# GNN layer kernel: more directly gathered edge columns, a column-ordered source index loaded in two parts, and on-chip scratch buffers merged to make room

A Trainium2 kernel in raw Bass, reviewed for correctness before it was run.

## The reference

~~~python
import numpy as np
import jax
import jax.numpy as jnp
def _softmax(x, axis=-1):
    return jax.nn.softmax(x, axis=axis)
def _gelu(x):
    return jax.nn.gelu(x, approximate=True)
def _silu(x):
    return jax.nn.silu(x)
def _sigmoid(x):
    return jax.nn.sigmoid(x)
def _layernorm(x, axis=-1, eps=1e-05):
    m = jnp.mean(x, axis=axis, keepdims=True)
    v = jnp.var(x, axis=axis, keepdims=True)
    return (x - m) / jnp.sqrt(v + eps)
def _scatter_add(tgt, idx, src, axis=0):
    return tgt.at[idx].add(src)
def _segment_sum(src, seg, n):
    return jax.ops.segment_sum(src, seg, n)
kernel_name = 'mk_gnn_preln_d1_gnn_r8_e1dc40'
def setup_inputs(seed: int=0):
    np.random.seed(seed)
    _w = jnp.asarray
    def _rec_inputs():
        import jax
        import jax.numpy as jnp
        _gk = jax.random.key(seed)
        x = -0.000202 + 1 * jax.random.normal(jax.random.fold_in(_gk, 1), (12500, 128), jnp.float32)
        src = jax.random.randint(jax.random.fold_in(_gk, 2), (200000,), 0, 12500, jnp.int32)
        dst = jax.random.randint(jax.random.fold_in(_gk, 3), (200000,), 0, 12500, jnp.int32)
        _o = jnp.argsort(dst, stable=True)
        src = src[_o]
        dst = dst[_o]
        edge_attr_128 = -8.16379e-05 + 0.999858 * jax.random.normal(jax.random.fold_in(_gk, 12), (200000, 128), jnp.float32)
        edge_weight = jax.random.uniform(jax.random.fold_in(_gk, 13), (200000,), jnp.float32, 0.0, 0.999998)
        return (x, src, dst, edge_attr_128, edge_weight)
    x, src, dst, edge_attr_128, edge_weight = _rec_inputs()
    def _L0_gnn_setup():
        import jax, jax.numpy as jnp
        import numpy as np
        N_NODES = 6250
        N_EDGES = 100000
        D = 128
        EPS = 1e-12
        key = jax.random.key(seed)
        ks = jax.random.split(key, 12)
        s = 1.0 / np.sqrt(D)
        return {'node_features': jax.random.normal(ks[0], (N_NODES, D), jnp.float32), 'edge_features': jax.random.normal(ks[1], (N_EDGES, D), jnp.float32), 'src': jax.random.randint(ks[2], (N_EDGES,), 0, N_NODES, jnp.int32), 'dst': jax.random.randint(ks[3], (N_EDGES,), 0, N_NODES, jnp.int32), 'edge_weight_raw': jax.random.uniform(ks[4], (N_EDGES,), jnp.float32), 'W_pool': jax.random.normal(ks[5], (D, D), jnp.float32) * s, 'b_pool': jnp.zeros((D,), jnp.float32), 'W1_self': jax.random.normal(ks[6], (D, D), jnp.float32) * s, 'W1_neigh': jax.random.normal(ks[7], (D, D), jnp.float32) * s, 'b1': jnp.zeros((D,), jnp.float32), 'W2_self': jax.random.normal(ks[8], (D, D), jnp.float32) * s, 'W2_neigh': jax.random.normal(ks[9], (D, D), jnp.float32) * s, 'b2': jnp.zeros((D,), jnp.float32)}
    _L0_gnn_all = _L0_gnn_setup()
    _L0_gnn_in = {k: v for k, v in _L0_gnn_all.items() if k in ('W_pool', 'b_pool', 'W1_self', 'W1_neigh', 'b1', 'W2_self', 'W2_neigh', 'b2')}
    del _L0_gnn_all
    return {'x': x, 'src': src, 'dst': dst, 'edge_attr_128': edge_attr_128, 'edge_weight': edge_weight, 'L0_gnn_W_pool': _L0_gnn_in['W_pool'], 'L0_gnn_b_pool': _L0_gnn_in['b_pool'], 'L0_gnn_W1_self': _L0_gnn_in['W1_self'], 'L0_gnn_W1_neigh': _L0_gnn_in['W1_neigh'], 'L0_gnn_b1': _L0_gnn_in['b1'], 'L0_gnn_W2_self': _L0_gnn_in['W2_self'], 'L0_gnn_W2_neigh': _L0_gnn_in['W2_neigh'], 'L0_gnn_b2': _L0_gnn_in['b2']}
def reference(x, src, dst, edge_attr_128, edge_weight, L0_gnn_W_pool, L0_gnn_b_pool, L0_gnn_W1_self, L0_gnn_W1_neigh, L0_gnn_b1, L0_gnn_W2_self, L0_gnn_W2_neigh, L0_gnn_b2):
    import jax
    import jax.numpy as jnp
    def _L0_gnn_ref(node_features, edge_features, src, dst, edge_weight_raw, W_pool, b_pool, W1_self, W1_neigh, b1, W2_self, W2_neigh, b2):
        import jax, jax.numpy as jnp
        import numpy as np
        N_NODES = 6250
        N_EDGES = 100000
        D = 128
        EPS = 1e-12
        N = node_features.shape[0]
        deg = jax.ops.segment_sum(jnp.ones_like(edge_weight_raw), dst, num_segments=N)
        wsum = jax.ops.segment_sum(edge_weight_raw, dst, num_segments=N)
        w = edge_weight_raw / jnp.maximum(wsum, EPS)[dst]
        feat = jax.nn.relu(node_features @ W_pool + b_pool)
        msg = feat[src] * w[:, None]
        neigh = jax.ops.segment_max(msg, dst, num_segments=N)
        neigh = jnp.where(deg[:, None] > 0, neigh, 0.0)
        rst = node_features @ W1_self + neigh @ W1_neigh + b1
        nrm = jnp.linalg.norm(rst, axis=1, keepdims=True)
        rst = rst / jnp.maximum(nrm, EPS)
        h = jax.nn.relu(rst)
        msg2 = h[src] * w[:, None]
        neigh2 = jax.ops.segment_sum(msg2, dst, num_segments=N) / jnp.maximum(deg, 1.0)[:, None]
        out = jax.nn.relu(h @ W2_self + neigh2 @ W2_neigh + b2)
        return out
    h = jnp.maximum(_layernorm(x, axis=-1), 0.0)
    x = x + _L0_gnn_ref(h, edge_attr_128, src, dst, edge_weight, L0_gnn_W_pool, L0_gnn_b_pool, L0_gnn_W1_self, L0_gnn_W1_neigh, L0_gnn_b1, L0_gnn_W2_self, L0_gnn_W2_neigh, L0_gnn_b2)
    return x
_drawn_inputs = setup_inputs
def setup_inputs(seed=0):
    import zlib
    import numpy as np
    out = dict(_drawn_inputs(seed))
    spreads = {'L0_gnn_b_pool': (0.0, 0.8), 'L0_gnn_b1': (0.0, 0.8), 'L0_gnn_b2': (0.0, 0.1)}
    factors = {'edge_weight': 8.0, 'L0_gnn_W_pool': 8.0, 'L0_gnn_W1_neigh': 8.0, 'L0_gnn_W2_neigh': 8.0}
    for name, (base, spread) in spreads.items():
        noise = np.random.default_rng([zlib.crc32(name.encode()), seed]).standard_normal(out[name].shape)
        drawn = base * np.exp(spread * noise) if base else spread * noise
        out[name] = jnp.asarray(drawn.astype(out[name].dtype))
    for name, factor in factors.items():
        out[name] = (out[name] * factor).astype(out[name].dtype)
    return out
~~~

## The kernel before

This version passed the check below.

~~~python
from contextlib import ExitStack
import concourse.bass as bass
from concourse import mybir
P = 128
D = 128
N = 12500
E = 200000
NT = 98
NP = NT * P
TS = 1563
EP = TS * P
T = 16
NB = (TS + T - 1) // T
GT = 4
NGR = (NT + GT - 1) // GT
NG = 16
NS = 3
RW = D + 1
NRS = 3
K = 72
NGX = NGR + K // GT
XAT = {320 + 8 * i: i for i in range(K)}
SEQ = [t for t in range(TS) if t not in XAT]
AT = {t: K + n for n, t in enumerate(SEQ)}
H0 = 30
LOADS = [1, 1, 2, 4, 5, 6, 6]
NEG = -1.0e38
TINY = 1e-12
ALU = mybir.AluOpType
ACT = mybir.ActivationFunctionType
F32 = mybir.dt.float32
BF16 = mybir.dt.bfloat16
I32 = mybir.dt.int32
def tiles_of(g):
    if g >= NGR:
        return range(NGR * GT + (g - NGR) * GT, NGR * GT + (g - NGR + 1) * GT)
    return range(g * GT, min(g * GT + GT, NT))
def steps_of(b):
    return range(b * T, min(b * T + T, TS))
def hist_of(b):
    return [k for k in (2 * (b - H0), 2 * (b - H0) + 1) if 0 <= k < NB]
def build(nc, x, src, dstx, ew, w_pool, b_pool, w1s, w1n, b1, w2s, w2n, b2, out):
    feat = nc.dram_tensor("feat_tab", (NP, D), F32).ap()
    htab = nc.dram_tensor("h_tab", (NP, D), F32).ap()
    scan1 = nc.dram_tensor("scan1", (EP, RW), F32).ap()
    scan2 = nc.dram_tensor("scan2", (EP, D), F32).ap()
    with ExitStack() as ctx:
        def sb(name, shape, dt=F32):
            return ctx.enter_context(nc.sbuf_tensor(name, shape, dt))
        def ps(name, shape, dt=F32):
            return ctx.enter_context(nc.psum_tensor(name, shape, dt))
        def sem(name):
            return ctx.enter_context(nc.semaphore(name))
        A = sb("A", [P, NT, D])
        G = sb("G", [P, NG, D])
        S = sb("S", [P, NS, T, RW])
        HI = sb("HI", [P, 2, T, NT], BF16)
        LB32 = sb("LB32", [P, T * P])
        LO = LB32[:, :].bitcast(BF16).rearrange("p (k t n) -> p k t n", k=2, t=T)
        TMP = LB32[:, 0:TS]
        SRC = sb("SRC", [P, TS], I32)
        CUR = sb("CUR", [P, TS], I32)
        PRV = sb("PRV", [P, TS], I32)
        EW = sb("EW", [P, TS])
        M = sb("M", [P, TS])
        C = sb("C", [P, TS])
        WS = sb("WS", [P, TS])
        HB = sb("HB", [P, TS], BF16)
        LB = sb("LB", [P, TS], BF16)
        U = sb("U", [P, K * D])
        XR = U[:, :].rearrange("p (k d) -> p k d", d=D)
        at = [0]
        def part(*shape):
            n = 1
            for k in shape:
                n *= k
            at[0] += n
            assert at[0] <= K * D
            v = U[:, at[0] - n:at[0]]
            return v.rearrange("p (a b c) -> p a b c", b=shape[1], c=shape[2])
        NR = part(NRS, GT, RW)
        NTT = part(2, GT, P)
        RST = part(3, GT, D)
        X = part(3, GT, D)
        BB = sb("BB", [P, D])
        F = sb("F", [P, 3, GT, D])
        FR = sb("FR", [P, RW])
        CX = sb("CX", [P, P + 1])
        W = sb("W", [P, 5, D])
        BR = sb("BR", [1, 2, D])
        ident = sb("ident", [P, P])
        upper = sb("upper", [P, P])
        ones = sb("ones", [P, P])
        iot = sb("iot", [P, P], I32)
        iob = sb("iob", [P, P], BF16)
        qi = sb("qi", [P, 1], I32)
        qb = sb("qb", [P, 1])
        qf = sb("qf", [P, 1])
        cnt = sb("cnt", [P, 1])
        q = sb("q", [P, 1], I32)
        ac = sb("ac", [P, 1])
        eqf = sb("eqf", [P, 1])
        dg = sb("dg", [P, 2, P])
        abc = sb("abc", [P, P])
        cbc = sb("cbc", [P, P])
        cwx = sb("cwx", [P, P + 1])
        cw1 = sb("cw1", [P, 1])
        scr = sb("scr", [P, P])
        eps5 = sb("eps5", [P, 1])
        st6 = sb("st6", [P, 2, GT, 6])
        mv = sb("mv", [P, NGX * GT, 2])
        sd = sb("sd", [P, NGX * GT])
        rstd = sb("rstd", [P, NGX * GT])
        nmr = sb("nmr", [P, NGX * GT])
        deg = sb("deg", [P, NT])
        tot = sb("tot", [P, NT])
        inc = sb("inc", [P, NT])
        ef = sb("ef", [P, NT])
        eidx = sb("eidx", [P, NT], I32)
        has = sb("has", [P, NT])
        rdeg = sb("rdeg", [P, NT])
        sc1 = sb("sc1", [P, NT])
        sc2 = sb("sc2", [P, NT])
        ss = sb("ss", [P, NT])
        nr = sb("nr", [P, NT])
        rn = sb("rn", [P, NT])
        pT = [ps(f"pT{i}", [P, GT, P]) for i in range(2)]
        pM = [ps(f"pM{i}", [P, GT, D]) for i in range(2)]
        pH = ps("pH", [P, 512])
        pR = [ps(f"pR{i}", [P, 512]) for i in range(2)]
        pC = ps("pC", [P, 512])
        s_w = sem("s_w")
        s_b = sem("s_b")
        s_bb = sem("s_bb")
        s_src = sem("s_src")
        s_dst = sem("s_dst")
        s_ew = sem("s_ew")
        s_cst = sem("s_cst")
        s_x = [sem(f"s_x{i}") for i in range(len(LOADS))]
        s_add = sem("s_add")
        s_var = sem("s_var")
        s_sq = sem("s_sq")
        s_st = sem("s_st")
        s_norm = sem("s_norm")
        s_tp = sem("s_tp")
        s_h0 = sem("s_h0")
        s_pm = sem("s_pm")
        s_feat = sem("s_feat")
        s_fst = [sem(f"s_fst{i}") for i in range(3)]
        s_v = sem("s_v")
        s_dg = sem("s_dg")
        s_bc = sem("s_bc")
        s_q = sem("s_q")
        s_g = [sem(f"s_g{i}") for i in range(NG)]
        s_mul = sem("s_mul")
        s_cmb = sem("s_cmb")
        s_wc = sem("s_wc")
        s_sst = [sem(f"s_sst{i}") for i in range(NS)]
        s_oh = sem("s_oh")
        s_hist = sem("s_hist")
        s_hc = sem("s_hc")
        s_cum = sem("s_cum")
        s_e = sem("s_e")
        s_rp = sem("s_rp")
        s_rc = sem("s_rc")
        s_lt = sem("s_lt")
        s_cx = sem("s_cx")
        s_cp = sem("s_cp")
        s_fg = sem("s_fg")
        s_ff = sem("s_ff")
        s_fs = sem("s_fs")
        s_n = [sem(f"s_n{i}") for i in range(NRS * GT)]
        s_sc = sem("s_sc")
        s_mt = sem("s_mt")
        s_nt = sem("s_nt")
        s_mm = sem("s_mm")
        s_rst = sem("s_rst")
        s_ssq = sem("s_ssq")
        s_nsq = sem("s_nsq")
        s_rn = sem("s_rn")
        s_hn = sem("s_hn")
        s_hst = [sem(f"s_hst{i}") for i in range(3)]
        s_qt = sem("s_qt")
        s_qh = sem("s_qh")
        s_qp = sem("s_qp")
        s_qc = sem("s_qc")
        s_x2 = [sem(f"s_xx{i}") for i in range(3)]
        s_y = sem("s_y")
        s_ost = [sem(f"s_ost{i}") for i in range(3)]
        def rows(tab, g):
            n = len(tiles_of(g))
            return tab[g * GT * P:(g * GT + n) * P, :].rearrange("(j p) d -> p j d", p=P)
        def uses(slot, n, of):
            return len(range(slot, of, n))
        def all_done(eng, sems, of, times=1):
            for i, s in enumerate(sems):
                eng.wait_ge(s, 16 * uses(i, len(sems), of) * times)
        def arrived(eng, sems, i, of=0):
            n = len(sems)
            eng.wait_ge(sems[i % n], 16 * (uses(i % n, n, of) + i // n + 1))
        def raw(g):
            if g >= NGR:
                return XR[:, (g - NGR) * GT:(g - NGR + 1) * GT, :]
            return A[:, g * GT:g * GT + len(tiles_of(g)), :]
        def turned(g):
            return F[:, g % 3, :, :] if g >= NGR else raw(g)
        def projected(g):
            return raw(g) if g >= NGR else F[:, g % 3, 0:len(tiles_of(g)), :]
        def raw_arrived(eng, g):
            if g >= NGR:
                for i in range((g - NGR) * GT, (g - NGR + 1) * GT):
                    arrived(eng, s_g, i)
            else:
                eng.wait_ge(s_x[max(i for i in range(len(LOADS)) if sum(LOADS[:i]) <= g)], 16)
        block = ctx.enter_context(nc.Block())
        @block.sync
        def _(sp):
            def load_x(g):
                sp.dma_start(X[:, g % 3, 0:len(tiles_of(g)), :], rows(x, g)).then_inc(s_x2[g % 3], 16)
            sp.dma_start(SRC[:, :], src.rearrange("(p t) -> p t", p=P)).then_inc(s_src, 16)
            g = 0
            for i, n in enumerate(LOADS):
                a, c = g * GT, min((g + n) * GT, NT)
                sp.dma_start(A[:, a:c, :], x[a * P:c * P, :].rearrange("(j p) d -> p j d", p=P)).then_inc(s_x[i], 16)
                g += n
                if i == 1:
                    sp.dma_start(W[:, 0, :], w_pool).then_inc(s_w, 16)
                    sp.dma_start(BB[:, :], b_pool.rearrange("(a d) -> a d", a=1).to_broadcast([P, D])).then_inc(s_bb, 16)
                if i == 3:
                    sp.dma_start(CUR[:, :], dstx[1:EP + 1].rearrange("(p t) -> p t", p=P)).then_inc(s_dst, 16)
                    sp.dma_start(PRV[:, :], dstx[0:EP].rearrange("(p t) -> p t", p=P)).then_inc(s_dst, 16)
                    sp.dma_start(EW[:, :], ew.rearrange("(p t) -> p t", p=P)).then_inc(s_ew, 16)
            for i, b in enumerate((b1, b2)):
                sp.dma_start(BR[:, i, :], b.rearrange("(a d) -> a d", a=1)).then_inc(s_b, 16)
            for i, w in enumerate((w1s, w1n, w2s, w2n)):
                sp.dma_start(W[:, i + 1, :], w).then_inc(s_b, 16)
            for g in range(NGR):
                sp.wait_ge(s_feat, g + 1)
                sp.dma_start(rows(feat, g), F[:, g % 3, 0:len(tiles_of(g)), :]).then_inc(s_fst[g % 3], 16)
            def store_blocks(phase):
                w = RW if phase == 0 else D
                tab = (scan1 if phase == 0 else scan2).rearrange("(p t) d -> p t d", p=P)
                for b in range(NB):
                    r = steps_of(b)
                    sp.wait_ge(s_cmb, phase * TS + r[-1] + 1)
                    if phase == 0:
                        sp.wait_ge(s_wc, b + 1)
                    sp.dma_start(tab[:, r[0]:r[-1] + 1, :], S[:, b % NS, 0:len(r), 0:w])\
                        .then_inc(s_sst[b % NS], 16)
            store_blocks(0)
            for g in range(NGR):
                sp.wait_ge(s_hn, g + 1)
                sp.dma_start(rows(htab, g), A[:, g * GT:g * GT + len(tiles_of(g)), :])\
                    .then_inc(s_hst[g % 3], 16)
            store_blocks(1)
            for g in range(3):
                load_x(g)
            for g in range(NGR):
                sp.wait_ge(s_y, g + 1)
                sp.dma_start(rows(out, g), F[:, g % 3, 0:len(tiles_of(g)), :]).then_inc(s_ost[g % 3], 16)
                if g + 3 < NGR:
                    load_x(g + 3)
            all_done(sp, s_ost, NGR)
        @block.gpsimd
        def _(pool):
            pool.memset(ident[:, :], 0.0).then_inc(s_cst, 1)
            pool.memset(ones[:, :], 1.0).then_inc(s_cst, 1)
            pool.memset(upper[:, :], 1.0).then_inc(s_cst, 1)
            pool.iota(iot[:, :], pattern=[[1, P]], base=0, channel_multiplier=0).then_inc(s_cst, 1)
            pool.iota(qi[:, :], pattern=[[0, 1]], base=-1, channel_multiplier=TS).then_inc(s_cst, 1)
            pool.wait_ge(s_cst, 5)
            pool.affine_select(out=ident[:, :], in_=ident[:, :], compare_op=ALU.not_equal, fill=1.0,
                               base=0, pattern=[[1, P]], channel_multiplier=-1).then_inc(s_cst, 1)
            pool.affine_select(out=upper[:, :], in_=upper[:, :], compare_op=ALU.is_ge, fill=0.0,
                               base=0, pattern=[[1, P]], channel_multiplier=-1).then_inc(s_cst, 1)
            def gather(dst, table, idx, s):
                pool.indirect_dma_start(out=dst, out_offset=None, in_=table,
                                        in_offset=bass.IndirectOffsetOnAxis(ap=idx, axis=0)).then_inc(s, 16)
            def edge_phase(phase):
                table = (feat, htab)[phase]
                for t in range(TS) if phase else SEQ:
                    n = TS + t if phase else AT[t]
                    if phase:
                        pool.wait_ge(s_cmb, TS + t - NG + 1)
                    elif n - NG >= K:
                        pool.wait_ge(s_cmb, SEQ[n - NG - K] + 1)
                    else:
                        pool.wait_ge(s_g[n % NG], 16 * (n // NG))
                    gather(G[:, n % NG, :], table, SRC[:, t:t + 1], s_g[n % NG])
            def fix_runs(phase):
                tab = (scan1, scan2)[phase]
                w = (RW, D)[phase]
                all_done(pool, s_sst, NB, phase + 1)
                if phase == 0:
                    pool.wait_ge(s_q, 1)
                gather(FR[:, 0:w], tab, q[:, 0:1], s_fg)
                pool.wait_ge(s_ff, phase + 1)
                pool.indirect_dma_start(out=tab, out_offset=bass.IndirectOffsetOnAxis(ap=q[:, 0:1], axis=0),
                                        in_=FR[:, 0:w], in_offset=None).then_inc(s_fs, 16)
                pool.wait_ge(s_fs, 16 * (phase + 1))
            def node_rows(phase):
                tab = (scan1, scan2)[phase]
                w = (RW, D)[phase]
                if phase == 0:
                    pool.wait_ge(s_e, 1)
                for j in range(NT):
                    g = j // GT
                    if j % GT == 0 and g >= NRS:
                        pool.wait_ge(s_mt, phase * NGR + g - NRS + 1)
                    gather(NR[:, g % NRS, j % GT, 0:w], tab, eidx[:, j:j + 1], s_n[j % (NRS * GT)])
            pool.wait_ge(s_src, 16)
            for t, i in XAT.items():
                if i >= NG:
                    pool.wait_ge(s_g[i % NG], 16 * (i // NG))
                gather(XR[:, i, :], x, SRC[:, t:t + 1], s_g[i % NG])
            all_done(pool, s_fst, NGR)
            edge_phase(0)
            fix_runs(0)
            node_rows(0)
            all_done(pool, s_hst, NGR)
            edge_phase(1)
            fix_runs(1)
            node_rows(1)
        @block.scalar
        def _(act):
            def deviation(g):
                r = tiles_of(g)
                act.wait_ge(s_var, g + 1)
                act.activation(sd[:, r[0]:r[-1] + 1], mv[:, r[0]:r[-1] + 1, 1], ACT.Sqrt,
                               bias=eps5[:, 0:1]).then_inc(s_sq, 1)
            def normalise(g):
                act.wait_ge(s_st, g + 1)
                for j in tiles_of(g):
                    v = raw(g)[:, j % GT, :]
                    ins = act.activation(v, v, ACT.Relu, scale=rstd[:, j:j + 1], bias=nmr[:, j:j + 1])
                ins.then_inc(s_norm, 1)
            def rectify(g):
                act.wait_ge(s_add, g + 1)
                act.activation(projected(g), projected(g), ACT.Relu).then_inc(s_feat, 1)
            act.wait_ge(s_v, 1)
            for i in range(NGR + 3):
                if i < NGR:
                    deviation(i)
                if 0 <= i - 1 < NGR:
                    normalise(i - 1)
                if 0 <= i - 3 < NGR:
                    rectify(i - 3)
            def multiply(phase, t):
                n = TS + t if phase else AT.get(t)
                if n is None:
                    act.wait_ge(s_feat, NGR + XAT[t] // GT + 1)
                    v = XR[:, XAT[t], :]
                else:
                    arrived(act, s_g, n)
                    v = G[:, n % NG, :]
                act.activation(v, v, ACT.Copy, scale=EW[:, t:t + 1]).then_inc(s_mul, 1)
            act.wait_ge(s_ew, 16)
            for b in range(NB):
                for t in steps_of(b):
                    multiply(0, t)
                act.wait_ge(s_rp, b + 1)
                act.activation(A[:, b, :], pR[b % 2][:, 0:D], ACT.Copy).then_inc(s_rc, 1)
                if b < NGX - NGR:
                    deviation(NGR + b)
                if 0 <= b - 1 < NGX - NGR:
                    normalise(NGR + b - 1)
                if 0 <= b - 3 < NGX - NGR:
                    rectify(NGR + b - 3)
            for i in range(NGR + 1):
                if i < NGR:
                    r = tiles_of(i)
                    act.wait_ge(s_rst, i + 1)
                    for j in r:
                        ins = act.activation(F[:, i % 3, j % GT, :], RST[:, i % 3, j % GT, :], ACT.Square,
                                             accum_out=ss[:, j:j + 1])
                    ins.then_inc(s_ssq, 1)
                    act.wait_ge(s_ssq, i + 1)
                    act.activation(nr[:, r[0]:r[-1] + 1], ss[:, r[0]:r[-1] + 1], ACT.Sqrt).then_inc(s_nsq, 1)
                g = i - 1
                if g >= 0:
                    act.wait_ge(s_rn, g + 1)
                    for j in tiles_of(g):
                        ins = act.activation(A[:, j, :], RST[:, g % 3, j % GT, :], ACT.Relu,
                                             scale=rn[:, j:j + 1])
                    ins.then_inc(s_hn, 1)
            for b in range(NB):
                for t in steps_of(b):
                    multiply(1, t)
                act.wait_ge(s_qt, b + 1)
                act.activation(NTT[:, 0, b % 2, :], pR[0][:, 0:P], ACT.Copy).then_inc(s_qh, 1)
                if b == 0:
                    all_done(act, s_hst, NGR)
                act.wait_ge(s_qp, b + 1)
                act.activation(A[:, b, :], pR[1][:, 0:D], ACT.Copy).then_inc(s_qc, 1)
        @block.vector
        def _(dve):
            chain = [0]
            def link(ins):
                chain[0] += 1
                ins.then_inc(s_v, 1)
                dve.wait_ge(s_v, chain[0])
            link(dve.memset(eps5[:, :], 1e-5))
            def stats(g):
                raw_arrived(dve, g)
                for j in tiles_of(g):
                    ins = dve.bn_stats(st6[:, g % 2, j % GT, :], raw(g)[:, j % GT, :])
                link(ins)
                for j in tiles_of(g):
                    ins = dve.bn_aggr(mv[:, j, :], st6[:, g % 2, j % GT, :])
                ins.then_inc(s_var, 1)
            def scales(g):
                r = tiles_of(g)
                c = slice(r[0], r[-1] + 1)
                dve.wait_ge(s_sq, g + 1)
                link(dve.reciprocal(rstd[:, c], sd[:, c]))
                dve.scalar_tensor_tensor(out=nmr[:, c], in0=mv[:, c, 0], scalar=-1.0, in1=rstd[:, c],
                                         op0=ALU.mult, op1=ALU.mult).then_inc(s_st, 1)
            def turn(g):
                dve.wait_ge(s_tp, g + 1)
                if g == NGR:
                    all_done(dve, s_fst, NGR)
                if g >= NGR + 3:
                    dve.wait_ge(s_pm, g - 2)
                dve.tensor_copy(turned(g), pT[g % 2][:, 0:len(tiles_of(g)), :]).then_inc(s_h0, 1)
            def add_bias(g):
                dve.wait_ge(s_pm, g + 1)
                if 3 <= g < NGR:
                    arrived(dve, s_fst, g - 3)
                n = len(tiles_of(g))
                dve.tensor_tensor(projected(g), pM[g % 2][:, 0:n, :],
                                  BB[:, :].unsqueeze(1).to_broadcast([P, n, D]), ALU.add).then_inc(s_add, 1)
            dve.wait_ge(s_bb, 16)
            for i in range(NGR + 3):
                if i < NGR:
                    stats(i)
                if 0 <= i - 1 < NGR:
                    scales(i - 1)
                if 0 <= i - 2 < NGR:
                    turn(i - 2)
                if 0 <= i - 3 < NGR:
                    add_bias(i - 3)
                if i == 12:
                    dve.wait_ge(s_dst, 32)
                    link(dve.tensor_tensor(M[:, :], CUR[:, :], PRV[:, :], ALU.is_equal))
                    link(dve.tensor_scalar(C[:, :], M[:, :], -NEG, NEG, ALU.mult, ALU.add))
            dve.wait_ge(s_ew, 16)
            dve.wait_ge(s_cst, 7)
            def prelude():
                dve.tensor_copy(TMP[:, :], CUR[:, :])
                link(dve.tensor_copy(qb[:, :], qi[:, :]))
                dve.tensor_tensor(eqf[:, :], TMP[:, 0:1], TMP[:, TS - 1:TS], ALU.is_equal)
                link(dve.tensor_scalar(WS[:, :], TMP[:, :], TMP[:, 0:1], None, ALU.is_equal, ALU.add,
                                       accum_out=cnt[:, :]))
                link(dve.tensor_tensor(ac[:, :], eqf[:, :], M[:, 0:1], ALU.mult))
                dve.tensor_tensor(q[:, :], qb[:, :], cnt[:, :], ALU.add).then_inc(s_q, 1)
                link(dve.tensor_tensor_scan(TMP[:, :], M[:, :], EW[:, :], 0.0, ALU.mult, ALU.add))
                dve.tensor_scalar(dg[:, 0, :], ident[:, :], ac[:, 0:1], None, ALU.mult)
                dve.tensor_scalar(dg[:, 1, :], ident[:, :], TMP[:, TS - 1:TS], None, ALU.mult).then_inc(s_dg, 1)
                dve.memset(CX[:, 0:1], 0.0)
                dve.memset(cwx[:, 0:1], 0.0)
                dve.tensor_scalar(PRV[:, :], CUR[:, :], 7, None, ALU.logical_shift_right)
                link(dve.tensor_copy(iob[:, :], iot[:, :]))
                dve.tensor_copy(HB[:, :], PRV[:, :])
                dve.wait_ge(s_bc, 1)
                link(dve.tensor_copy(abc[:, :], pC[:, 0:P]))
                link(dve.tensor_scalar(cbc[:, :], abc[:, :], -NEG, NEG, ALU.mult, ALU.add))
                link(dve.tensor_tensor_scan(cwx[:, 1:P + 1], abc[:, :], pC[:, P:2 * P], 0.0, ALU.mult, ALU.add))
                link(dve.tensor_tensor(scr[:, :], cwx[:, 0:P], ident[:, :], ALU.mult))
                link(dve.tensor_reduce(cw1[:, :], scr[:, :], mybir.AxisListType.X, ALU.add))
                link(dve.tensor_tensor_scan(WS[:, :], M[:, :], EW[:, :], cw1[:, 0:1], ALU.mult, ALU.add))
                link(dve.tensor_scalar(CUR[:, :], CUR[:, :], 127, None, ALU.bitwise_and))
                link(dve.tensor_copy(LB[:, :], CUR[:, :]))
            def combine(phase, t):
                b, i = t // T, t % T
                n = TS + t if phase else AT.get(t)
                g = XR[:, XAT[t], :] if n is None else G[:, n % NG, :]
                o = S[:, b % NS, i, 0:D]
                if i == 0 and b >= NS:
                    arrived(dve, s_sst, b - NS, phase * NB)
                elif i == 0 and phase:
                    dve.wait_ge(s_sst[b], 16 * uses(b, NS, NB))
                dve.wait_ge(s_mul, phase * TS + t + 1)
                if t == 0:
                    dve.tensor_copy(o, g).then_inc(s_cmb, 1)
                    return
                dve.wait_ge(s_cmb, phase * TS + t)
                prev = S[:, (t - 1) // T % NS, (t - 1) % T, 0:D]
                if phase == 0:
                    ins = dve.scalar_tensor_tensor(out=o, in0=prev, scalar=C[:, t:t + 1], in1=g,
                                                   op0=ALU.add, op1=ALU.max)
                else:
                    ins = dve.scalar_tensor_tensor(out=o, in0=prev, scalar=M[:, t:t + 1], in1=g,
                                                   op0=ALU.mult, op1=ALU.add)
                ins.then_inc(s_cmb, 1)
            def one_hots(k):
                r = steps_of(k)
                n = len(r)
                if k >= 2:
                    dve.wait_ge(s_hist, k - 1)
                c = slice(r[0], r[-1] + 1)
                dve.tensor_tensor(HI[:, k % 2, 0:n, :], HB[:, c].unsqueeze(2).to_broadcast([P, n, NT]),
                                  iob[:, 0:NT].unsqueeze(1).to_broadcast([P, n, NT]), ALU.is_equal)
                dve.tensor_tensor(LO[:, k % 2, 0:n, :], LB[:, c].unsqueeze(2).to_broadcast([P, n, P]),
                                  iob[:, :].unsqueeze(1).to_broadcast([P, n, P]),
                                  ALU.is_equal).then_inc(s_oh, 1)
            def run_ends():
                dve.wait_ge(s_hist, NB)
                dve.tensor_copy(deg[:, :], pH[:, 0:NT]).then_inc(s_hc, 1)
                dve.wait_ge(s_hc, 1)
                dve.tensor_scalar(has[:, :], deg[:, :], 1.0, None, ALU.min)
                link(dve.tensor_scalar(ef[:, :], deg[:, :], 1.0, None, ALU.max))
                link(dve.reciprocal(rdeg[:, :], ef[:, :]))
                dve.wait_ge(s_cum, 1)
                link(dve.tensor_copy(tot[:, :], pC[:, 384:384 + NT]))
                link(dve.tensor_tensor_scan(inc[:, :], ones[:, 0:NT], tot[:, :], 0.0, ALU.mult, ALU.add))
                link(dve.scalar_tensor_tensor(out=ef[:, :], in0=inc[:, :], scalar=-1.0, in1=tot[:, :],
                                              op0=ALU.add, op1=ALU.subtract))
                link(dve.tensor_tensor(inc[:, :], ef[:, :], pC[:, 256:256 + NT], ALU.add))
                dve.tensor_scalar(eidx[:, :], inc[:, :], 0.0, None, ALU.max).then_inc(s_e, 1)
            def carry(phase):
                w = (abc, cbc)[phase == 0]
                dve.wait_ge(s_lt, phase + 1)
                dve.tensor_tensor_scan(CX[:, 1:P + 1], w[:, :], pC[:, 0:P], 0.0,
                                       (ALU.mult, ALU.add)[phase == 0],
                                       (ALU.add, ALU.max)[phase == 0]).then_inc(s_cx, 1)
                dve.wait_ge(s_cp, phase + 1)
                link(dve.tensor_scalar(scr[:, :], pC[:, P:2 * P], (M, C)[phase == 0][:, 0:1], None,
                                       (ALU.mult, ALU.add)[phase == 0]))
                dve.wait_ge(s_fg, 16 * (phase + 1))
                dve.tensor_tensor(FR[:, 0:D], FR[:, 0:D], scr[:, :],
                                  (ALU.add, ALU.max)[phase == 0]).then_inc(s_ff, 1)
            for b in range(NB):
                for t in steps_of(b):
                    combine(0, t)
                if b == 0:
                    prelude()
                r = steps_of(b)
                dve.tensor_copy(S[:, b % NS, 0:len(r), D], WS[:, r[0]:r[-1] + 1]).then_inc(s_wc, 1)
                for k in hist_of(b):
                    one_hots(k)
                if b == H0 + NB // 2 + 1:
                    run_ends()
                if b < NGX - NGR:
                    stats(NGR + b)
                if 0 <= b - 1 < NGX - NGR:
                    scales(NGR + b - 1)
                if 0 <= b - 2 < NGX - NGR:
                    turn(NGR + b - 2)
                if 0 <= b - 3 < NGX - NGR:
                    add_bias(NGR + b - 3)
            carry(0)
            dve.wait_ge(s_rc, NB)
            def scale_rows(phase, g):
                r = tiles_of(g)
                c = slice(r[0], r[-1] + 1)
                n = len(r)
                for j in r:
                    arrived(dve, s_n, j, phase * NT)
                if phase == 0:
                    link(dve.tensor_scalar(sc2[:, c], NR[:, g % NRS, 0:n, D], TINY, None, ALU.max))
                    link(dve.reciprocal(sc1[:, c], sc2[:, c]))
                    link(dve.tensor_tensor(sc1[:, c], sc1[:, c], has[:, c], ALU.mult))
                    dve.tensor_tensor(sc2[:, c], sc1[:, c], rdeg[:, c], ALU.mult)
                sc = (sc1, sc2)[phase]
                for j in r:
                    ins = dve.tensor_scalar(NR[:, g % NRS, j % GT, 0:D], NR[:, g % NRS, j % GT, 0:D],
                                            sc[:, j:j + 1], None, ALU.mult)
                ins.then_inc(s_sc, 1)
            def copy_rows(phase, g):
                n = len(tiles_of(g))
                k = phase * NGR + g
                dve.wait_ge(s_mt, k + 1)
                if g >= 2:
                    dve.wait_ge(s_mm, k - 1)
                dve.tensor_copy(NTT[:, g % 2, 0:n, :], pT[g % 2][:, 0:n, :]).then_inc(s_nt, 1)
            for i in range(NGR + 3):
                if i < NGR:
                    scale_rows(0, i)
                g = i - 1
                if 0 <= g < NGR:
                    copy_rows(0, g)
                g = i - 2
                if 0 <= g < NGR:
                    n = len(tiles_of(g))
                    dve.wait_ge(s_mm, g + 1)
                    if g >= 3:
                        dve.wait_ge(s_hn, g - 2)
                    dve.tensor_tensor(RST[:, g % 3, 0:n, :], pM[g % 2][:, 0:n, :],
                                      A[:, g * GT:g * GT + n, :], ALU.add).then_inc(s_rst, 1)
                g = i - 3
                if 0 <= g < NGR:
                    r = tiles_of(g)
                    c = slice(r[0], r[-1] + 1)
                    dve.wait_ge(s_nsq, g + 1)
                    link(dve.tensor_scalar(nr[:, c], nr[:, c], TINY, None, ALU.max))
                    dve.reciprocal(rn[:, c], nr[:, c]).then_inc(s_rn, 1)
            for t in range(TS):
                combine(1, t)
            carry(1)
            dve.wait_ge(s_qc, NB)
            for i in range(NGR + 2):
                if i < NGR:
                    scale_rows(1, i)
                g = i - 1
                if 0 <= g < NGR:
                    copy_rows(1, g)
                g = i - 2
                if 0 <= g < NGR:
                    n = len(tiles_of(g))
                    dve.wait_ge(s_mm, NGR + g + 1)
                    link(dve.tensor_tensor(RST[:, g % 3, 0:n, :], pM[g % 2][:, 0:n, :],
                                           A[:, g * GT:g * GT + n, :], ALU.add))
                    arrived(dve, s_x2, g)
                    if g >= 3:
                        arrived(dve, s_ost, g - 3)
                    dve.scalar_tensor_tensor(out=F[:, g % 3, 0:n, :], in0=RST[:, g % 3, 0:n, :], scalar=0.0,
                                             in1=X[:, g % 3, 0:n, :], op0=ALU.max,
                                             op1=ALU.add).then_inc(s_y, 1)
        @block.tensor
        def _(pe):
            def project(o, lhs, w, b):
                ins = pe.matmul(o, lhs, W[:, w, :], start=True, stop=b is None)
                if b is not None:
                    ins = pe.matmul(o, ones[0:1, :], BR[:, b, :], start=False, stop=True)
                return ins
            def turn(g):
                pe.wait_ge(s_norm, g + 1)
                if g >= 2:
                    pe.wait_ge(s_h0, g - 1)
                for j in tiles_of(g):
                    ins = pe.transpose(pT[g % 2][:, j % GT, :], raw(g)[:, j % GT, :], ident[:, :])
                ins.then_inc(s_tp, 1)
            def pool_features(g):
                pe.wait_ge(s_h0, g + 1)
                if g >= 2:
                    pe.wait_ge(s_add, g - 1)
                for j in tiles_of(g):
                    ins = project(pM[g % 2][:, j % GT, :], turned(g)[:, j % GT, :], 0, None)
                ins.then_inc(s_pm, 1)
            pe.wait_ge(s_cst, 7)
            pe.wait_ge(s_w, 16)
            for i in range(NGR + 1):
                if i < NGR:
                    turn(i)
                if i >= 1:
                    pool_features(i - 1)
            pe.wait_ge(s_b, 96)
            def histogram(k):
                pe.wait_ge(s_oh, k + 1)
                r = steps_of(k)
                for i, t in enumerate(r):
                    ins = pe.matmul(pH[:, 0:NT], LO[:, k % 2, i, :], HI[:, k % 2, i, :],
                                    start=(t == 0), stop=(t == TS - 1))
                ins.then_inc(s_hist, 1)
            for b in range(NB):
                if b >= 2:
                    pe.wait_ge(s_rc, b - 1)
                project(pR[b % 2][:, 0:D], A[:, b, :], 1, 0).then_inc(s_rp, 1)
                if b == 1:
                    pe.wait_ge(s_dg, 1)
                    pe.matmul(pC[:, 0:P], ones[:, :], dg[:, 0, :], start=True, stop=True)
                    pe.matmul(pC[:, P:2 * P], ones[:, :], dg[:, 1, :], start=True, stop=True).then_inc(s_bc, 1)
                if 0 <= b - 2 < NGX - NGR:
                    turn(NGR + b - 2)
                if 0 <= b - 3 < NGX - NGR:
                    pool_features(NGR + b - 3)
                for k in hist_of(b):
                    histogram(k)
                if b == H0 + NB // 2 + 1:
                    pe.wait_ge(s_hc, 1)
                    pe.matmul(pC[:, 256:256 + NT], upper[:, :], deg[:, :], start=True, stop=True)
                    pe.matmul(pC[:, 384:384 + NT], ones[:, :], deg[:, :], start=True,
                              stop=True).then_inc(s_cum, 1)
            def carry(phase):
                pe.wait_ge(s_cmb, (phase + 1) * TS)
                last = TS - 1
                pe.transpose(pC[:, 0:P], S[:, last // T % NS, last % T, 0:D], ident[:, :]).then_inc(s_lt, 1)
                pe.wait_ge(s_cx, phase + 1)
                pe.transpose(pC[:, P:2 * P], CX[:, 0:P], ident[:, :]).then_inc(s_cp, 1)
            def node_stage(phase, read):
                for i in range(NGR + 1):
                    if i < NGR:
                        k = phase * NGR + i
                        pe.wait_ge(s_sc, k + 1)
                        if k >= 2:
                            pe.wait_ge(s_nt, k - 1)
                        for j in tiles_of(i):
                            ins = pe.transpose(pT[i % 2][:, j % GT, :], NR[:, i % NRS, j % GT, 0:D],
                                               ident[:, :])
                        ins.then_inc(s_mt, 1)
                    g = i - 1
                    if g >= 0:
                        pe.wait_ge(s_nt, phase * NGR + g + 1)
                        if g >= 2:
                            pe.wait_ge(read, g - 1)
                        for j in tiles_of(g):
                            ins = project(pM[g % 2][:, j % GT, :], NTT[:, g % 2, j % GT, :],
                                          (2, 4)[phase], None)
                        ins.then_inc(s_mm, 1)
            carry(0)
            node_stage(0, s_rst)
            pe.wait_ge(s_hn, NGR)
            for b in range(NB):
                pe.wait_ge(s_cmb, TS + steps_of(b)[0])
                if b >= 1:
                    pe.wait_ge(s_qh, b)
                pe.transpose(pR[0][:, 0:P], A[:, b, :], ident[:, :]).then_inc(s_qt, 1)
                pe.wait_ge(s_qh, b + 1)
                if b >= 1:
                    pe.wait_ge(s_qc, b)
                project(pR[1][:, 0:D], NTT[:, 0, b % 2, :], 3, 1).then_inc(s_qp, 1)
            carry(1)
            node_stage(1, s_y)
_NAMES = ["x", "src", "dstx", "ew", "w_pool", "b_pool", "w1s", "w1n", "b1", "w2s", "w2n", "b2"]
def kernel(x, src, dst, edge_attr_128, edge_weight, L0_gnn_W_pool, L0_gnn_b_pool, L0_gnn_W1_self,
           L0_gnn_W1_neigh, L0_gnn_b1, L0_gnn_W2_self, L0_gnn_W2_neigh, L0_gnn_b2):
    import numpy as np
    import concourse.bacc as bacc
    from concourse.bass_utils import run_bass_kernel_spmd
    def filled(a, before, n, value):
        a = np.asarray(a)
        o = np.full((n,) + a.shape[1:], value, a.dtype)
        o[before:before + a.shape[0]] = a
        return o
    dstx = filled(dst, 1, EP + 1, N)
    dstx[0] = -1
    given = [filled(x, 0, NP, 0), filled(src, 0, EP, 0), dstx, filled(edge_weight, 0, EP, 0),
             L0_gnn_W_pool, L0_gnn_b_pool, L0_gnn_W1_self, L0_gnn_W1_neigh, L0_gnn_b1,
             L0_gnn_W2_self, L0_gnn_W2_neigh, L0_gnn_b2]
    nc = bacc.Bacc("TRN2", target_bir_lowering=False, num_devices=1)
    arrays, args = {}, []
    for name, a in zip(_NAMES, given):
        a = np.ascontiguousarray(np.asarray(a))
        arrays[f"in_{name}"] = a
        args.append(nc.dram_tensor(f"in_{name}", a.shape, mybir.dt.from_np(a.dtype), kind="ExternalInput").ap())
    out = nc.dram_tensor("out_0", (NP, D), F32, kind="ExternalOutput").ap()
    build(nc, *args, out)
    r = run_bass_kernel_spmd(nc, [arrays], core_ids=[0])
    return r.results[0]["out_0"][:N]
~~~

## The change

The change raises from 72 to 88 the number of edge columns whose features are computed straight from gathered rows of `x`, so more gather work runs before the feature table is complete. The host permutes the source indices so that these columns come first. A small first load then releases their gathers early, and the rest of the indices arrives later. SBUF for the larger `U` comes from placing `HI` and `LO` over the dead `CUR` and `PRV` in one buffer `CP`, and from placing `TMP` in the last slot of `S` before that slot is first used.

~~~diff
--- before.py
+++ after.py
@@ -16,15 +16,17 @@
 NG = 16
 NS = 3
 RW = D + 1
 NRS = 3
-K = 72
+K = 88
+LOADS = [1, 1, 2, 4, 5, 6, 6]
 NGX = NGR + K // GT
 XAT = {320 + 8 * i: i for i in range(K)}
 SEQ = [t for t in range(TS) if t not in XAT]
 AT = {t: K + n for n, t in enumerate(SEQ)}
 H0 = 30
-LOADS = [1, 1, 2, 4, 5, 6, 6]
+def column(t):
+    return XAT[t] if t in XAT else AT[t]
 NEG = -1.0e38
 TINY = 1e-12
 ALU = mybir.AluOpType
 ACT = mybir.ActivationFunctionType
@@ -53,15 +55,16 @@
             return ctx.enter_context(nc.semaphore(name))
         A = sb("A", [P, NT, D])
         G = sb("G", [P, NG, D])
         S = sb("S", [P, NS, T, RW])
-        HI = sb("HI", [P, 2, T, NT], BF16)
-        LB32 = sb("LB32", [P, T * P])
-        LO = LB32[:, :].bitcast(BF16).rearrange("p (k t n) -> p k t n", k=2, t=T)
-        TMP = LB32[:, 0:TS]
+        TMP = S[:, NS - 1, :, :].rearrange("p t d -> p (t d)")[:, 0:TS]
         SRC = sb("SRC", [P, TS], I32)
-        CUR = sb("CUR", [P, TS], I32)
-        PRV = sb("PRV", [P, TS], I32)
+        nh, nl = T * NT, T * P
+        CP = sb("CP", [P, nh + nl])
+        CUR = CP[:, 0:TS].bitcast(I32)
+        PRV = CP[:, nh:nh + TS].bitcast(I32)
+        HI = CP[:, 0:nh].bitcast(BF16).rearrange("p (k t n) -> p k t n", k=2, t=T)
+        LO = CP[:, nh:nh + nl].bitcast(BF16).rearrange("p (k t n) -> p k t n", k=2, t=T)
         EW = sb("EW", [P, TS])
         M = sb("M", [P, TS])
         C = sb("C", [P, TS])
         WS = sb("WS", [P, TS])
@@ -131,8 +134,9 @@
         pC = ps("pC", [P, 512])
         s_w = sem("s_w")
         s_b = sem("s_b")
         s_bb = sem("s_bb")
+        s_srcx = sem("s_srcx")
         s_src = sem("s_src")
         s_dst = sem("s_dst")
         s_ew = sem("s_ew")
         s_cst = sem("s_cst")
@@ -216,9 +220,9 @@
         @block.sync
         def _(sp):
             def load_x(g):
                 sp.dma_start(X[:, g % 3, 0:len(tiles_of(g)), :], rows(x, g)).then_inc(s_x2[g % 3], 16)
-            sp.dma_start(SRC[:, :], src.rearrange("(p t) -> p t", p=P)).then_inc(s_src, 16)
+            sp.dma_start(SRC[:, 0:K], src[:, 0:K]).then_inc(s_srcx, 16)
             g = 0
             for i, n in enumerate(LOADS):
                 a, c = g * GT, min((g + n) * GT, NT)
                 sp.dma_start(A[:, a:c, :], x[a * P:c * P, :].rearrange("(j p) d -> p j d", p=P)).then_inc(s_x[i], 16)
@@ -226,8 +230,9 @@
                 if i == 1:
                     sp.dma_start(W[:, 0, :], w_pool).then_inc(s_w, 16)
                     sp.dma_start(BB[:, :], b_pool.rearrange("(a d) -> a d", a=1).to_broadcast([P, D])).then_inc(s_bb, 16)
                 if i == 3:
+                    sp.dma_start(SRC[:, K:TS], src[:, K:TS]).then_inc(s_src, 16)
                     sp.dma_start(CUR[:, :], dstx[1:EP + 1].rearrange("(p t) -> p t", p=P)).then_inc(s_dst, 16)
                     sp.dma_start(PRV[:, :], dstx[0:EP].rearrange("(p t) -> p t", p=P)).then_inc(s_dst, 16)
                     sp.dma_start(EW[:, :], ew.rearrange("(p t) -> p t", p=P)).then_inc(s_ew, 16)
             for i, b in enumerate((b1, b2)):
@@ -285,9 +290,10 @@
                     elif n - NG >= K:
                         pool.wait_ge(s_cmb, SEQ[n - NG - K] + 1)
                     else:
                         pool.wait_ge(s_g[n % NG], 16 * (n // NG))
-                    gather(G[:, n % NG, :], table, SRC[:, t:t + 1], s_g[n % NG])
+                    c = column(t)
+                    gather(G[:, n % NG, :], table, SRC[:, c:c + 1], s_g[n % NG])
             def fix_runs(phase):
                 tab = (scan1, scan2)[phase]
                 w = (RW, D)[phase]
                 all_done(pool, s_sst, NB, phase + 1)
@@ -307,13 +313,14 @@
                     g = j // GT
                     if j % GT == 0 and g >= NRS:
                         pool.wait_ge(s_mt, phase * NGR + g - NRS + 1)
                     gather(NR[:, g % NRS, j % GT, 0:w], tab, eidx[:, j:j + 1], s_n[j % (NRS * GT)])
-            pool.wait_ge(s_src, 16)
+            pool.wait_ge(s_srcx, 16)
             for t, i in XAT.items():
                 if i >= NG:
                     pool.wait_ge(s_g[i % NG], 16 * (i // NG))
-                gather(XR[:, i, :], x, SRC[:, t:t + 1], s_g[i % NG])
+                gather(XR[:, i, :], x, SRC[:, i:i + 1], s_g[i % NG])
+            pool.wait_ge(s_src, 16)
             all_done(pool, s_fst, NGR)
             edge_phase(0)
             fix_runs(0)
             node_rows(0)
@@ -723,9 +730,11 @@
         o[before:before + a.shape[0]] = a
         return o
     dstx = filled(dst, 1, EP + 1, N)
     dstx[0] = -1
-    given = [filled(x, 0, NP, 0), filled(src, 0, EP, 0), dstx, filled(edge_weight, 0, EP, 0),
+    order = sorted(range(TS), key=column)
+    srcs = filled(src, 0, EP, 0).reshape(P, TS)[:, order]
+    given = [filled(x, 0, NP, 0), srcs, dstx, filled(edge_weight, 0, EP, 0),
              L0_gnn_W_pool, L0_gnn_b_pool, L0_gnn_W1_self, L0_gnn_W1_neigh, L0_gnn_b1,
              L0_gnn_W2_self, L0_gnn_W2_neigh, L0_gnn_b2]
     nc = bacc.Bacc("TRN2", target_bir_lowering=False, num_devices=1)
     arrays, args = {}, []
~~~

## The check

The check is the build for the chip, then a run in the instruction-level simulator with its race detector on. The run must end, and the outputs must be finite and agree with the reference within bounds. The ways it can end:

A. it passes
B. a data race: two accesses to the same memory (SBUF, PSUM or DRAM) that nothing orders, a PSUM bank conflict among them
C. a semaphore race: a wait that different increments can meet, or an increment or clear that is not ordered with a wait and can change what the wait sees
D. deadlock or hang: instructions wait on each other for ever, whether the build finds the cycle, the simulator stops, or the run times out
E. NaN or inf turns up in an output or on the way
F. wrong values: finite, but they differ from the reference by more than the check allows
G. a read of memory that was never written or still holds another tile's data, or an access out of bounds
H. the build refuses the kernel: no space, an operand or instruction that the hardware rules do not allow, or a check of the builder such as low-precision accumulation
I. the chip stops the program with an error

## The review, before the run

**`TMP` in slot 2 of `S` (least trusted).** The slot holds 16·129 = 2064 floats and `TMP` needs 1563. The (t d) merge is contiguous.
- Only `prelude()` touches `TMP`. It runs on DVE at `b == 0`, after combines that write slot 0 only.
- The first other writer of slot 2 is `combine(0, 32)`, on the same engine.
- The last `TMP` read is the `dg[:, 1, :]` product. Many `link(...)` waits follow it on DVE, so the reuse is ordered.
- The store of block 2 waits for `s_cmb` ≥ 48 and `s_wc` ≥ 3. No DMA or other engine sees `TMP`.
- Column D of slot 2 is rewritten from `WS` before that store.

**`CP`: `CUR`/`HI` and `PRV`/`LO`.**
- nh = 1568 ≥ 1563 and nl = 2048 ≥ 1563, so the two halves are disjoint.
- As bf16 they give 3136 = 2·16·98 and 4096 = 2·16·128, which match the rearranges.
- Both loads are waited on by `dve.wait_ge(s_dst, 32)`.
- `CUR` is last read by the linked copy into `LB`. `PRV` is last read by the copy into `HB`, which later linked instructions follow.
- The first `one_hots` is at block 30, on the same engine. PE reads `HI` and `LO` only after `s_oh`, and writes from k = 2 on wait for `s_hist`.
- `TMP` no longer overlaps `LO`.

**Permuted `SRC`.**
- `column` maps the 88 `XAT` steps to 0..87 and `SEQ` to 88..1562, a bijection. `order` is its inverse, so column c holds step `order[c]`.
- Direct gathers use `SRC[:, i:i + 1]`. Both edge phases use `column(t)`.
- `EW`, `M`, `C`, `CUR` and `PRV` stay in natural order and are still indexed by t.
- The first part is waited on with `s_srcx` ≥ 16. The second is waited on with `s_src` ≥ 16 before `edge_phase(0)`. The two loads write disjoint bytes and have separate semaphores, each raised once.

**`s_g` counts with K = 88.**
- Step n = 88 uses slot 8 and waits for 80. Gathers 8, 24, 40, 56 and 72 give exactly that.
- Step n = 96 uses slot 0 and waits for 96, given by the six gathers 0..80.
- From n = 104 the wait is `s_cmb` ≥ `SEQ[n - 104] + 1`, the former user of that G slot.
- The last phase-0 n is 1562, so phase 1 continues at 1563 without a gap. The last 16 steps are not in `XAT` (its maximum is 1016), so the phase-1 wait frees the right slot.

**Extra groups.** NGX = 25 + 22 = 47.
- The staged work ends at block 24, before the histogram starts at block 30.
- Group q is rectified at block q + 3 and first multiplied at block 20 + 2q, so it is always earlier.
- DVE, PE and ACT keep the same stage offsets, so no new wait cycle appears.
- `F[:, g % 3]` is protected by `s_pm` ≥ g − 2, and `pT` and `pM` by `s_h0` and `s_add`.
- The last group, 46, has the same bank parity as the old last group, 42. Later users follow DVE and ACT instructions that already waited for it.

**Overlays in `U`.** `NR`, `NTT`, `RST` and `X` use 5644 of 11264 columns. They are written only after phase 0 has consumed every `XR` column.

**Space.** Removed: 6272 + 8192 + 12504 bytes. Added: 14464 + 8192 + 320. The net is about 4 KB smaller, near 205.5 KB per partition. The Trainium skill's SBUF page gives about 208 KiB usable. Semaphores number about 100.

**Dtypes.** `CUR` and `PRV` are same-size I32 views, so their DMAs do not cast. The partial-slice bitcasts start on aligned addresses. A builder that disliked a bitcast of a slice is the remaining build doubt.

**Numerics.** The same operations act on the same values. The 16 extra columns take a path already used by 72.

Chances: A 92%, B 2%, C 1%, D 1%, E 0.5%, F 1%, G 0.5%, H 2%, I 0%.

Forecast: A.

## The result

The version passed the check.

## Which parts matter

Each of these was run through the same check:

- the change without its part at lines 230 to 230 (from `sp.dma_start(CUR[:, :], dstx[1:EP + 1].rearrange("(p t) -> p t", p=P))`) of the kernel before: deadlocked ("DeadlockException: Deadlock detected! / simulate(): machine quiescent with 34 timeline(s) still parked — deadlock: /   core 0 I-1091: parked on SemWait { wait: SyncWait { sync_type: semaphore, id: 104, ant_name: Some("s_src"), wait_mode: sem_ge_imm, wait_value: Some(16), wait_reg: None }, receive_overhead_ns: 8 }")
- the change without its part at lines 289 to 311 (from `gather(G[:, n % NG, :], table, SRC[:, t:t + 1], s_g[n % NG])`) of the kernel before: passed the check

## Why

**The second source load.** `sp.dma_start(SRC[:, K:TS], src[:, K:TS]).then_inc(s_src, 16)` is the only increment of `s_src`. In code order, gpsimd issues the 88 direct gathers, stops at `pool.wait_ge(s_src, 16)`, and only then enters `edge_phase(0)`. The run without that load deadlocked, parked on `s_src` at 16, because nothing else could raise it. The load and the wait belong together.

**The first source load.** `SRC[:, 0:K]` raises `s_srcx`, and `pool.wait_ge(s_srcx, 16)` stands before the direct gathers. The two loads write disjoint columns and have their own semaphores.

**The permutation.** `order = sorted(range(TS), key=column)` puts step `order[c]` in column c, and `column` is a bijection onto 0..1562. So `SRC[:, column(t)]` holds step t's source, and for a direct step `column(t)` is `i`.

**What the second run says.** Lines 289 to 311 hold two changed lines: the `gather(G...)` index and the wait on `s_srcx`. Without that part, edge gathers read `SRC[:, t:t + 1]` from the permuted table.
- `column(t)` differs from t for every t from 0 to 1016. That gives 929 wrong columns among 1475 `SEQ` steps in phase 0, and 1017 of 1563 in phase 1.
- The indices stay valid but name other nodes, and the check still passed. Its value comparison therefore does not see this mistake. The mapping rests on the code, not on the pass.
- A likely reason, not run: the output is `x` plus a ReLU term built from unit-norm rows, so that term is small beside `x`, and the bounds are not given.
- In the same run the direct gathers had no wait on `s_srcx`, only on the later load's `s_src`. No race was reported, so the detector's silence does not show that the first load is covered by a wait on its own semaphore.

**`TMP` in `S` slot 2.** `prelude()` runs at `b == 0`, after combines that write slot 0 alone. `combine(0, 32)` is the first other writer of slot 2 and comes later on the same engine, after many `link(...)` waits. The slot has 2064 floats for 1563. A view on slot 0 instead would overwrite block 0 before `store_blocks` passes `s_wc` (not run).

**`CP`.** `CUR` and `PRV` are consumed in `prelude()`. `HI` and `LO` are first written by `one_hots` at block 30, on the same engine, and 1568 and 2048 words both hold 1563. A histogram starting before `prelude()` would destroy `CUR` (not run).

**`s_g` with K = 88.** Gather n = 88 uses slot 8 and waits for 80, which gathers 8, 24, 40, 56 and 72 supply. Gather n = 96 waits for 96 from six gathers. From n = 104 to the end of phase 0, `SEQ[n - NG - K] + 1` names the former user of the slot.

**Extra groups.** Group q is rectified in block q + 3 and first multiplied in block 20 + 2q. The last one ends in block 24.

**Space.** The buffers shrink by 26968 bytes and grow by 22976 per partition, and the build accepted the layout.

## On a chip

The code waits for each part of `SRC` on its own semaphore, which is what the DMA page asks for, since it says that DMAs on one queue need not complete in order. The run without lines 289 to 311 passed with no wait on `s_srcx`, only one on the later load's `s_src`, so a pass in the simulator does not show that the first load is waited on through its own semaphore. Nothing shown settles timing on a chip.

## The review in hindsight

The forecast was right. The deciding steps were the counts: `s_g` at the change from direct to table gathers, the block in which each extra group is rectified against the block that multiplies it, and the lifetimes of `TMP` and of `CP` on the Vector engine.

"`column` maps the 88 `XAT` steps to 0..87 and `SEQ` to 88..1562, a bijection" deserves credit beyond the forecast. The run with edge gathers left at `SRC[:, t:t + 1]` passed the check, so the mapping of the edge gathers is established by reading this line together with the two about `order` and the device indices, not by the pass.

One remark carries no weight, though the sentence after it in the review gives the right kind of reason. The same bank parity of groups 46 and 42 is not what keeps the later users of `pT` and `pM` safe. PE's `carry(0)` waits for `s_cmb` at `TS`, and DVE reaches that count only after the last extra group's work in block 24.

## What to carry to other kernels

When an index table is permuted on the host, prove by reading that every device index uses the same map: here a run that read the wrong column in more than a thousand steps still passed the value comparison. When one load is split, pair each part with its own semaphore and a wait before its first reader; the run without the second load deadlocked on exactly that wait. The DMA page says that completion on one queue is not ordered, so a wait on a later load does not cover an earlier one that runs on DMA engines the later one does not use.
